# A change to a kernel

A Trainium2 kernel in raw Bass. Each change is traced through the code before it is run; then its result is given, and at the end why.

## The inputs

From the reference program:

~~~python
kernel_name = 'mk_sandwich_d1_jaxref_r8_67650f'
_drawn_inputs = setup_inputs
def setup_inputs(seed: int=0):
    np.random.seed(seed)
    _w = jnp.asarray
    def _L0_attn_setup():
        import jax, jax.numpy as jnp
        import numpy as np
        B, T, C = (4, 512, 256)
        key = jax.random.key(seed)
        k0, k1, k2, k3 = jax.random.split(key, 4)
        s = 0.02
        x = jax.random.normal(k0, (B, T, C), jnp.float32)
        W_act = jax.random.normal(k1, (C, 2 * C), jnp.float32) * s
        W_val = jax.random.normal(k2, (C, C), jnp.float32) * s
        W_rec = jax.random.normal(k3, (C, 2 * C), jnp.float32) * s
        return {'x': x, 'W_act': W_act, 'W_val': W_val, 'W_rec': W_rec}
    _L0_attn_in = _L0_attn_setup()
    def _L0_ffn_setup():
        import jax, jax.numpy as jnp
        import numpy as np
        B, S, H = (2, 64, 256)
        E, I, K = (64, 176, 6)
        NS = 2
        SH_I = I * NS
        key = jax.random.key(seed)
        ks = jax.random.split(key, 6)
        s = 0.02
        return {'hidden_states': jax.random.normal(ks[0], (B, S, H), jnp.float32), 'gate_w': jax.random.normal(ks[1], (E, H), jnp.float32) * s, 'experts_w1': jax.random.normal(ks[2], (E, I, H), jnp.float32) * s, 'experts_w2': jax.random.normal(ks[3], (E, H, I), jnp.float32) * s, 'shared_gate_up': jax.random.normal(ks[4], (2 * SH_I, H), jnp.float32) * s, 'shared_down': jax.random.normal(ks[5], (H, SH_I), jnp.float32) * s}
    _L0_ffn_in = _L0_ffn_setup()
    _d = {'L0_attn_x': _L0_attn_in['x'], 'L0_attn_W_act': _L0_attn_in['W_act'], 'L0_attn_W_val': _L0_attn_in['W_val'], 'L0_attn_W_rec': _L0_attn_in['W_rec'], 'L0_ffn_gate_w': _L0_ffn_in['gate_w'], 'L0_ffn_experts_w1': _L0_ffn_in['experts_w1'], 'L0_ffn_experts_w2': _L0_ffn_in['experts_w2'], 'L0_ffn_shared_gate_up': _L0_ffn_in['shared_gate_up'], 'L0_ffn_shared_down': _L0_ffn_in['shared_down']}
    _x0 = _d['L0_attn_x']
    _d['L0_attn_x'] = jax.random.normal(jax.random.fold_in(jax.random.key(seed), 1), (2, 512, 256), dtype=_x0.dtype)
    del _x0
    return _d
def setup_inputs(seed=0):
    import zlib
    import numpy as np
    out = dict(_drawn_inputs(seed))
    spreads = {}
    factors = {}
    for name, (base, spread) in spreads.items():
        noise = np.random.default_rng([zlib.crc32(name.encode()), seed]).standard_normal(out[name].shape)
        drawn = base * np.exp(spread * noise) if base else spread * noise
        out[name] = jnp.asarray(drawn.astype(out[name].dtype))
    for name, factor in factors.items():
        out[name] = (out[name] * factor).astype(out[name].dtype)
    return out
~~~

## The kernel

This version passes the check below. Parts that the changes do not touch are left out, as marked.

~~~python
from contextlib import ExitStack
import concourse.bass as bass
from concourse import mybir
F32 = mybir.dt.float32
BF16 = mybir.dt.bfloat16
I32 = mybir.dt.int32
U32 = mybir.dt.uint32
ALU = mybir.AluOpType
ACT = mybir.ActivationFunctionType
AX = mybir.AxisListType
P = 128
EPS = 1e-5
TOPK = 6
SLOTS = P
EXTRA = 2
ACCS = 4
def moe_block(nc, x, w_act, w_rec, w_val, gate, w12, w2b, sgu, sd_a, sd_b, out):
    NTOK, C = x.shape
    NT = NTOK // P
    B = 2
    T = NTOK // B
    TB = T // P
    KC = C // P
    E = gate.shape[2]
    I = (w12.shape[2] - C) // KC
    IR = I - P
    IS = sgu.shape[2] // 2
    SC = [(0, P), (P, P), (2 * P, IS - 2 * P)]
    NB = E + EXTRA
    RC = 6
    TRASH = P
    AHEAD = 8
    assert NT == 8 and KC == 2 and B == 2 and E % 8 == 0 and 0 < IR <= 64 and len(SC) == 3
    x_rows = nc.dram_tensor("x_rows", [NTOK + TRASH, C], F32).ap()
    acc_rows = [nc.dram_tensor(f"acc_rows{j}", [NTOK + TRASH, C], F32).ap() for j in range(ACCS)]
    with ExitStack() as ctx:
        def sb(name, shape, dt=F32):
            return ctx.enter_context(nc.sbuf_tensor(name, shape, dt))
        def sem(name):
            return ctx.enter_context(nc.semaphore(name))
        bank = [ctx.enter_context(nc.psum_tensor(f"bank{i}", [P, 512], F32)) for i in range(8)]
# ... lines 42 to 45 left out
        trash_no = sb("trash_no", [P, 1])
        zeros = sb("zeros", [P, C])
        half_one = sb("half_one", [P, 2])
        pace = sb("pace", [P, 1])
# ... lines 50 to 57 left out
        work = sb("work", [P, NT, C])
# ... lines 59 to 61 left out
        Z = zbuf[:].rearrange("p (m b t) -> p m b t", m=2, b=B)
        mag2 = sb("mag2", [P, B, T])
        prod = sb("prod", [P, 2, T])
        hidT = sb("hidT", [P, 3, NTOK])
        inv = sb("inv", [P, B, T])
        peak = sb("peak", [P, B, T])
        r4 = sb("r4", [P, NT, C])
# ... lines 69 to 93 left out
        before = sb("before", [P, E])
# ... lines 95 to 114 left out
        part = (work, work2, zbuf[:].rearrange("p (c d) -> p c d", c=NT),
                hidT[:, 0:2, :].rearrange("p k n -> p (k n)").rearrange("p (c d) -> p c d", c=NT))
# ... lines 117 to 122 left out
        w_in = {n: sem(f"in_{n}") for n in ("wact", "wrec", "wval", "gate", "sgu", "sda", "sdb")}
# ... lines 124 to 129 left out
        norm_dve = sem("norm_dve")
        norm_act = sem("norm_act")
# ... lines 132 to 135 left out
        z_th = sem("z_th")
        z_relu = sem("z_relu")
        z_sq = sem("z_sq")
        mag_done = sem("mag_done")
        pk = sem("pk")
        inv_act = sem("inv_act")
        newton = sem("newton")
        kv_done = sem("kv_done")
        r_ps = sem("r_ps")
        r_th = sem("r_th")
# ... lines 146 to 162 left out
        gu_mul = sem("gu_mul")
        dn_ps = sem("dn_ps")
        dn_cp = sem("dn_cp")
# ... lines 166 to 171 left out
        paced = sem("paced")
# ... lines 173 to 186 left out
        fin_in = [sem(f"fin_in{q}") for q in range(4)]
        sum_pool = sem("sum_pool")
# ... lines 189 to 200 left out
        TURN = 16
        HEAD = 10
        LOOPS = (NB - 8 - HEAD) // TURN
        TAIL = HEAD + TURN * LOOPS
        LAST = NB + 1
# ... lines 206 to 216 left out
        def acc_of(i, c):
            return acc_by_block[TURN * i + c] if isinstance(i, int) else c % ACCS
        def added(i, c):
            e = TURN * i + c
            return 16 * acc_by_block[:e].count(acc_by_block[e]) if isinstance(i, int) else 64 * i + 16 * (c // ACCS)
        def exists(i, c):
            return not isinstance(i, int) or 0 <= TURN * i + c < NB
        def has_table(i, c):
            return not isinstance(i, int) or TURN * i + c <= NB
        def later(i, c, n):
            return not isinstance(i, int) or TURN * i + c >= n
        block = ctx.enter_context(nc.Block())
        @block.sync
        def _(sp):
            xt = x.rearrange("(c p) d -> p c d", p=P)
            for k in range(4):
                sp.dma_start(x_sb[:, 2 * k:2 * k + 2, :], xt[:, 2 * k:2 * k + 2, :]).then_inc(x_in[k], 16)
            sp.dma_start(wact_sb[:], w_act).then_inc(w_in["wact"], 16)
            sp.dma_start(wrec_sb[:], w_rec).then_inc(w_in["wrec"], 16)
            sp.dma_start(wval_sb[:], w_val).then_inc(w_in["wval"], 16)
            sp.dma_start(gate_sb[:], gate).then_inc(w_in["gate"], 16)
            sp.dma_start(sgu_sb[:], sgu).then_inc(w_in["sgu"], 16)
            sp.dma_start(sda_sb[:], sd_a).then_inc(w_in["sda"], 16)
            sp.dma_start(sdb_sb[:], sd_b).then_inc(w_in["sdb"], 16)
            def rows_of(j, q):
                return acc_rows[j][2 * P * q:2 * P * q + 2 * P, :].rearrange("(c p) d -> p c d", p=P)
# ... lines 243 to 302 left out
        def _(pool):
# ... lines 304 to 327 left out
                      allow_small_or_imprecise_dtypes=True).then_inc(consts, 1)
            pool.iota(ext_e[:], [[0, EXTRA], [1, E]], base=0, channel_multiplier=0,
                      allow_small_or_imprecise_dtypes=True).then_inc(consts, 1)
            pool.wait_ge(z_sq, 4)
            pool.tensor_tensor(mag2[:, 1, :], sq[:, 0, 1, :], sq[:, 1, 1, :], ALU.add).then_inc(mag_done, 1)
            pool.wait_ge(inv_act, 2)
            pool.wait_ge(pk, 2)
            pool.tensor_tensor(mag2[:, 1, :], inv[:, 1, :], inv[:, 1, :], ALU.mult).then_inc(newton, 1)
            pool.wait_ge(newton, 1)
            pool.tensor_tensor(mag2[:, 1, :], mag2[:, 1, :], peak[:, 1, :], ALU.mult).then_inc(newton, 1)
            pool.wait_ge(newton, 2)
            pool.tensor_scalar(mag2[:, 1, :], mag2[:, 1, :], -0.5, 1.5, ALU.mult, ALU.add).then_inc(newton, 1)
            pool.wait_ge(newton, 3)
            pool.tensor_tensor(inv[:, 1, :], mag2[:, 1, :], inv[:, 1, :], ALU.mult).then_inc(newton, 1)
            pool.wait_ge(xrow_out, 48)
            for j in range(1, ACCS):
                pool.wait_ge(acc_init[j], 16 * (NT + 1))
            def await_gather(i, c):
                e = TURN * i + c
                pool.wait_ge(idx_done, 4 * i + c // 4 + 1)
                if later(i, c, 8):
                    pool.wait_ge(tx_ps, e - 7)
            def gather(c):
                pool.indirect_dma_start(xg[:, c % 8, :], None, x_rows, bass.IndirectOffsetOnAxis(
                    ap=gat_idx[:, (c // 4) % 4, c % 4:c % 4 + 1], axis=0)).then_inc(gath[c % 8], 16)
# ... lines 353 to 357 left out
            def scatter(i, c):
                pool.indirect_dma_start(acc_rows[acc_of(i, c)], bass.IndirectOffsetOnAxis(
                    ap=gat_idx[:, (c // 4) % 4, c % 4:c % 4 + 1], axis=0), yS[:, c % 8, :], None,
                    compute_op=ALU.add).then_inc(scat[acc_of(i, c)], 16)
            pool.memset(pace[:], 0.0).then_inc(paced, 1)
            for e in range(3):
                await_gather(0, e)
                gather(e)
            def step(i, c):
                if isinstance(i, int):
                    if exists(i, c + 4):
# ... lines 369 to 377 left out
                elif c % 2 == 0:
                    for u in (c, c + 1):
                        await_gather(i, u + 4)
                        await_scatter(i, u - 4)
                    pool.wait_ge(paced, TURN // 2 * i + (c - HEAD) // 2 + 1)
                    pool.tensor_tensor(pace[:, 0:1], trash_no[:], trash_no[:], ALU.add).then_inc(paced, 1)
                    for u in (c, c + 1):
                        gather(u + 4)
# ... lines 386 to 388 left out
            for q in range(4):
                cs = slice(2 * q, 2 * q + 2)
                pool.wait_ge(fin_in1[q], 16)
                pool.tensor_tensor(part[2][:, cs, :], part[2][:, cs, :], work2[:, cs, :], ALU.add).then_inc(sum_pool, 1)
            for k in range(2):
                cs = slice(2 * k, 2 * k + 2)
                pool.wait_ge((norm_dve, norm_act)[k], 14)
                pool.tensor_tensor(work[:, cs, :], work[:, cs, :], x_sb[:, cs, :], ALU.add).then_inc(fin_pool, 1)
        @block.scalar
        def _(act):
            def first_rsqrt(q, c0):
                act.wait_ge(var_done, q + 1)
                act.activation(rs0[:, c0:c0 + TB], ve[:, c0:c0 + TB], ACT.Abs_reciprocal_sqrt).then_inc(rs_act, 1)
            def normalise(q, dst, src, c0):
                act.wait_ge(rstd_done, q + 1)
                act.wait_ge(shift_done, q + 1)
                for c in (c0 + 2, c0 + 3):
                    act.activation(dst[:, c, :], src[:, c, :], ACT.Identity, bias=shift[:, c:c + 1],
                                   scale=rstd[:, c:c + 1]).then_inc(norm_act, 1)
            def gate_z(b):
                for m in range(2):
                    n = 2 * b + m
                    act.wait_ge(z_ps, n + 1)
                    act.activation(Z[:, m, b, :], bank[4 + n][:], ACT.Tanh, scale=0.5).then_inc(z_th, 1)
                    act.wait_ge(z_th, n + 1)
                    act.activation(Z[:, m, b, :], Z[:, m, b, :], ACT.Relu).then_inc(z_relu, 1)
                    act.wait_ge(z_relu, n + 1)
                    act.activation(sq[:, m, b, :], Z[:, m, b, :], ACT.Square, bias=half_one[:, 1:2]).then_inc(z_sq, 1)
            def first_inv(b):
                act.wait_ge(pk, b + 1)
                act.activation(inv[:, b, :], peak[:, b, :], ACT.Abs_reciprocal_sqrt).then_inc(inv_act, 1)
            def gate_r(k):
                rk = r4[:, 2 * k:2 * k + 2, :]
                act.wait_ge(r_ps, k + 1)
                act.activation(rk, bank[k][:].rearrange("p (c d) -> p c d", c=2), ACT.Tanh, scale=0.5).then_inc(r_th, 1)
                act.wait_ge(r_th, k + 1)
                act.activation(rk, rk, ACT.Relu).then_inc(r_relu, 1)
                act.wait_ge(r_relu, k + 1)
                act.activation(rk, rk, ACT.Square, scale=0.5, bias=half_one[:, 0:1]).then_inc(r_sq, 1)
                act.wait_ge(r_sq, k + 1)
                act.activation(rk, rk, ACT.Square).then_inc(r4_done, 1)
            def gate_silu(n):
                rows = SC[n % 3][1]
                act.wait_ge(gu_ps, n + 1)
                if n >= 2:
                    act.wait_ge(gu_mul, n - 1)
                act.activation(gsil[0:rows, n % 2, :], bank[2 * (n % 2)][0:rows, :], ACT.Silu).then_inc(gu_sil, 1)
            def copy_down(k):
                act.wait_ge(dn_ps, k + 1)
                act.activation(y_sh[:, 2 * k:2 * k + 2, :], dn_b[k][:].rearrange("p (c d) -> p c d", c=2),
                               ACT.Copy).then_inc(dn_cp, 1)
# ... lines 440 to 449 left out
            act.wait_ge(xnT_ps, 4)
            act.activation(xnT[:, 1, 1, 1:T + 1], bank[3][:], ACT.Copy).then_inc(xnT_act, 1)
            gate_z(1)
            gate_r(0)
            gate_r(1)
            first_inv(1)
            for b in range(B):
                first_rsqrt(2 + 2 * b, TB * b)
                normalise(2 + 2 * b, work, work, TB * b)
                if b == 1:
                    copy_down(0)
                first_rsqrt(3 + 2 * b, TB * b)
                normalise(3 + 2 * b, x2n, x_sb, TB * b)
                if b == 1:
                    copy_down(1)
                act.wait_ge(x2T_ps, 2 * b + 2)
                act.activation(x2nT[:, 1, T * b:T * b + T], x2T_b[b][1][:], ACT.Copy).then_inc(x2T_act, 1)
                if b == 0:
                    gate_r(2)
                    gate_r(3)
                    for n in range(3):
                        gate_silu(n)
            for h in range(2):
                cs = slice(TB * h, TB * h + TB)
                act.wait_ge(lg_sub, h + 1)
                act.activation(prob[:, cs, :], below[:, cs, 0:E], ACT.Exp).then_inc(lg_exp, 1)
            for n in range(3, 6):
                gate_silu(n)
            for k in range(2, 4):
                copy_down(k)
            left_over = []
            def step(i, c):
                s = TURN * i + c
                if exists(i, c + 1):
# ... lines 484 to 508 left out
                    act.activation(hS[:, 0, :], h_b[0][:, 0:I], ACT.Silu).then_inc(o_h, 1)
            for h in range(2):
                first_rsqrt(6 + h, TB * h)
                normalise(6 + h, work, work, TB * h)
        @block.tensor
        def _(pe):
            def turn(b, src, dst):
                for k in range(KC):
                    for j in range(TB):
                        mm = pe.transpose(dst[k][:, P * j:P * j + P], src[:, TB * b + j, P * k:P * k + P], ident[:])
                    yield mm
            def product_z(b):
                for m in range(2):
                    for k in range(2 * KC):
                        late = k // KC
                        mm = pe.matmul(bank[4 + 2 * b + m][:], wact_sb[:, k, m, :], xnT[:, k % KC, b, late:late + T],
                                       start=(k == 0), stop=(k == 2 * KC - 1))
                    mm.then_inc(z_ps, 1)
            def product_r(n):
                for c in (2 * n, 2 * n + 1):
                    b, j = c // TB, c % TB
                    for k in range(2 * KC):
                        at = P * j + k // KC
                        mm = pe.matmul(bank[n][:, C * (c % 2):C * (c % 2) + C], xnT[:, k % KC, b, at:at + P],
                                       wrec_sb[:, k, :], start=(k == 0), stop=(k == 2 * KC - 1))
                mm.then_inc(r_ps, 1)
            def product_v(b):
                for c in range(TB * b, TB * b + TB):
                    for m in range(2):
                        mm = pe.matmul(bank[4 + c // 2][:, C * (c % 2):C * (c % 2) + C],
                                       Z[:, m, b, P * (c % TB):P * (c % TB) + P], wval_sb[:, m, :],
                                       start=(m == 0), stop=(m == 1))
                    if c % 2:
                        mm.then_inc(v_ps, 1)
            def logits(b):
                for c in range(TB * b, TB * b + TB):
                    for k in range(KC):
                        mm = pe.matmul(bank[4][:, E * c:E * c + E], x2nT[:, k, P * c:P * c + P], gate_sb[:, k, :],
                                       start=(k == 0), stop=(k == KC - 1))
                mm.then_inc(lg_ps, 1)
            def down(k):
                for c in (2 * k, 2 * k + 1):
                    for j, (_, rows) in enumerate(SC):
                        w = sda_sb[:, j, :] if j < 2 else sdb_sb[:]
                        mm = pe.matmul(dn_b[k][:, C * (c % 2):C * (c % 2) + C],
                                       hidT[0:rows, j, P * c:P * c + P], w, start=(j == 0), stop=(j == 2))
                mm.then_inc(dn_ps, 1)
            def gate_up(n):
                half, (at, rows) = n // 3, SC[n % 3]
                if n == 0:
                    pe.wait_ge(w_in["sgu"], 16)
                if n >= 2:
                    pe.wait_ge(gu_mul, n - 1)
                for g in range(2):
                    for k in range(KC):
                        mm = pe.matmul(bank[2 * (n % 2) + g][0:rows, :], sgu_sb[:, k, IS * g + at:IS * g + at + rows],
                                       x2nT[:, k, T * half:T * half + T], start=(k == 0), stop=(k == KC - 1))
                mm.then_inc(gu_ps, 1)
            def tables(i, c):
                e = TURN * i + c
                pe.wait_ge(hit_done, 2 * e + 2)
                if c % 4 == 0 and later(i, c, 4):
                    pe.wait_ge(sum_done, 4 * i + c // 4)
                at = RC * (c % 4)
                for t in range(NT):
                    mm = pe.matmul(tab_b[:, at:at + RC], hit[:, c % 2, :, t], tslice[:, c % 2, t, :],
                                   start=(t == 0), stop=(t == NT - 1))
                mm.then_inc(tab_ps, 1)
# ... lines 577 to 579 left out
            for mm in turn(0, work, bank[0:2]):
                mm.then_inc(xnT_ps, 1)
            pe.wait_ge(w_in["wact"], 16)
            pe.wait_ge(xnT_act, 2)
            product_z(0)
            pe.wait_ge(norm_dve, 4)
            pe.wait_ge(norm_act, 4)
            for mm in turn(1, work, bank[2:4]):
                mm.then_inc(xnT_ps, 1)
            pe.wait_ge(xnT_dve, 1)
            pe.wait_ge(xnT_act, 3)
            product_z(1)
            pe.wait_ge(w_in["wrec"], 16)
            for n in range(3):
                product_r(n)
            pe.wait_ge(w_in["wval"], 16)
            pe.wait_ge(kv_done, 1)
            pe.wait_ge(z_th, 2)
            product_v(0)
            product_r(3)
            pe.wait_ge(r_th, 2)
            pe.wait_ge(norm_dve, 8)
            pe.wait_ge(norm_act, 8)
            for mm in turn(0, x2n, x2T_b[0]):
                mm.then_inc(x2T_ps, 1)
            pe.wait_ge(w_in["gate"], 16)
            pe.wait_ge(x2T_dve, 1)
            pe.wait_ge(x2T_act, 1)
            pe.wait_ge(y_mul, 2)
            logits(0)
            pe.wait_ge(r_th, 4)
            for n in range(3):
                gate_up(n)
            pe.wait_ge(kv_done, 2)
            pe.wait_ge(z_th, 4)
            product_v(1)
            pe.wait_ge(w_in["sda"], 16)
            pe.wait_ge(w_in["sdb"], 16)
            pe.wait_ge(gu_mul, 3)
            down(0)
            down(1)
            pe.wait_ge(norm_dve, 12)
            pe.wait_ge(norm_act, 12)
            pe.wait_ge(y_mul, 4)
            for mm in turn(1, x2n, x2T_b[1]):
                mm.then_inc(x2T_ps, 1)
            pe.wait_ge(x2T_dve, 2)
            pe.wait_ge(x2T_act, 2)
            pe.wait_ge(lg_sub, 1)
            logits(1)
            gate_up(3)
            pe.wait_ge(mask_done, 2)
            pe.matmul(bank[6][:], tri[:], mask[:].rearrange("p c e -> p (c e)"), start=True, stop=False)
            for t in range(1, NT):
                mm = pe.matmul(bank[6][:, E * t:], ones[:], mask[:, 0:NT - t, :].rearrange("p c e -> p (c e)"),
                               start=False, stop=(t == NT - 1))
            mm.then_inc(rank_ps, 1)
            pe.wait_ge(dn_cp, 2)
            gate_up(4)
            for t in range(NT):
                mm = pe.matmul(bank[7][:, 0:E], ones[:], mask[:, t, :], start=(t == 0), stop=(t == NT - 1))
            mm.then_inc(rank_ps, 1)
            for e in range(4):
                tables(0, e)
            gate_up(5)
            for e in range(4, 8):
                tables(0, e)
            pe.wait_ge(gu_mul, 6)
            down(2)
            down(3)
            pe.wait_ge(rank_read, 2)
            def hidden(dst, xTe, w):
                for k in range(KC):
                    mm = pe.matmul(dst, xTe[:, k, :], w[:, I * k:I * k + I], start=(k == 0), stop=(k == KC - 1))
                return mm
            def turn_hidden(dst, h):
                pe.transpose(dst[:, 0:P], h[:, 0:P], ident[:])
                return pe.transpose(dst[0:IR, P:2 * P], h[:, P:I], ident[:])
            def output(dst, hTe, w, wr):
                pe.matmul(dst, hTe[:, 0, :], w[:, KC * I:KC * I + C], start=True, stop=False)
                return pe.matmul(dst, hTe[0:IR, 1, :], wr, start=False, stop=True)
# ... lines 661 to 707 left out
        def _(dve):
            count = [0]
            def mark(ins):
                count[0] += 1
                ins.then_inc(d, 1)
            def settle():
                dve.wait_ge(d, count[0])
            def link(ins):
                mark(ins)
                settle()
            def stats_of(src, cs):
                for c in cs:
                    mark(dve.bn_stats(stats[:, c, :], src[:, c, :]))
                settle()
                for c in cs:
                    mark(dve.bn_aggr(mv[:, c, :], stats[:, c, :]))
            def variances(c0):
                settle()
                cs = slice(c0, c0 + TB)
                dve.tensor_scalar(ve[:, cs], mv[:, cs, 1], EPS, None, ALU.add).then_inc(var_done, 1)
            def sharpen(q, c0):
                cs = slice(c0, c0 + TB)
                dve.wait_ge(rs_act, q + 1)
                link(dve.scalar_tensor_tensor(nt0[:, cs], rs0[:, cs], -0.5, rs0[:, cs], ALU.mult, ALU.mult))
                link(dve.tensor_tensor(nt1[:, cs], nt0[:, cs], ve[:, cs], ALU.mult))
                dve.scalar_tensor_tensor(rstd[:, cs], nt1[:, cs], 1.5, rs0[:, cs], ALU.add, ALU.mult
                                         ).then_inc(rstd_done, 1)
                dve.wait_ge(rstd_done, q + 1)
                dve.scalar_tensor_tensor(shift[:, cs], mv[:, cs, 0], -1.0, rstd[:, cs], ALU.mult, ALU.mult
                                         ).then_inc(shift_done, 1)
            def normalise(q, dst, src, c0):
                for c in (c0, c0 + 1):
                    dve.tensor_scalar(dst[:, c, :], src[:, c, :], mv[:, c, 0:1], rstd[:, c:c + 1],
                                      ALU.subtract, ALU.mult).then_inc(norm_dve, 1)
            for b in range(B):
                for k in (2 * b, 2 * b + 1):
# ... lines 744 to 749 left out
            dve.tensor_copy(xnT[:, 0, 1, 1:T + 1], bank[2][:]).then_inc(xnT_dve, 1)
            def running_max(b):
                dve.wait_ge(mag_done, b + 1)
                dve.tensor_tensor_scan(peak[:, b, :], mag2[:, b, :], mag2[:, b, :], 0.0, ALU.max, ALU.max).then_inc(pk, 1)
            def scale_z(b):
                for m in range(2):
                    mark(dve.scalar_tensor_tensor(Z[:, m, b, :], Z[:, m, b, :], 1.0, inv[:, b, :], ALU.add, ALU.mult))
                settle()
            UP = (1, 2, 4, 8)
            assert T % (2 * UP[-1]) == 0
            def multiply(hi, lo):
                n = hi.shape[2]
                pr, pi = (prod[:, k, 0:2 * n].rearrange("p (m n) -> p m n", m=2) for k in range(2))
                mark(dve.tensor_tensor(pr, lo[:, 0:1].to_broadcast([P, 2, n]), hi, ALU.mult))
                link(dve.tensor_tensor(pi, lo[:, 1:2].to_broadcast([P, 2, n]), hi[:, ::-1], ALU.mult))
                mark(dve.tensor_tensor(hi[:, 0], pr[:, 0], pi[:, 0], ALU.subtract))
                link(dve.tensor_tensor(hi[:, 1], pr[:, 1], pi[:, 1], ALU.add))
            def level(b, first, dist):
                multiply(Z[:, :, b, first:T:2 * dist], Z[:, :, b, first - dist:T - dist:2 * dist])
            def scan_up(b):
                for dist in UP:
                    level(b, 2 * dist - 1, dist)
            def scan_blocks(b):
                step = 2 * UP[-1]
                dist = step
                while dist < T:
                    multiply(Z[:, :, b, step - 1 + dist:T:step], Z[:, :, b, step - 1:T - dist:step])
                    dist *= 2
            def gate_up(n):
                half, rows = n // 3, SC[n % 3][1]
                dve.wait_ge(gu_sil, n + 1)
                dve.tensor_tensor(hidT[0:rows, n % 3, T * half:T * half + T], gsil[0:rows, n % 2, :],
                                  bank[2 * (n % 2) + 1][0:rows, :], ALU.mult).then_inc(gu_mul, 1)
            def residual(b):
                c0 = TB * b
                for k in range(2 * b, 2 * b + 2):
                    dve.wait_ge(v_ps, k + 1)
                    dve.wait_ge(r4_done, k + 1)
                    dve.tensor_tensor(work[:, 2 * k:2 * k + 2, :], bank[4 + k][:].rearrange("p (c d) -> p c d", c=2),
                                      r4[:, 2 * k:2 * k + 2, :], ALU.mult).then_inc(y_mul, 1)
                    dve.wait_ge(y_mul, k + 1)
                    stats_of(work, (2 * k, 2 * k + 1))
                variances(c0)
                sharpen(2 + 2 * b, c0)
                normalise(2 + 2 * b, work, work, c0)
                for done, cs in ((norm_dve, slice(c0, c0 + 2)), (norm_act, slice(c0 + 2, c0 + 4))):
                    dve.wait_ge(done, 2 * (3 + 2 * b))
                    link(dve.tensor_tensor(x_sb[:, cs, :], x_sb[:, cs, :], work[:, cs, :], ALU.add))
                    stats_of(x_sb, (cs.start, cs.start + 1))
                variances(c0)
                sharpen(3 + 2 * b, c0)
                normalise(3 + 2 * b, x2n, x_sb, c0)
            def columns(b):
                dve.wait_ge(x2T_ps, 2 * b + 1)
                dve.tensor_copy(x2nT[:, 0, T * b:T * b + T], x2T_b[b][0][:]).then_inc(x2T_dve, 1)
            lg = bank[4][:].rearrange("p (c e) -> p c e", c=NT)
            tb = table[:, 0:E, :, :].rearrange("p e c n -> p c e n")
            def below_max(h):
                cs = slice(TB * h, TB * h + TB)
                dve.wait_ge(lg_ps, h + 1)
                link(dve.tensor_reduce(lmax[:, cs], lg[:, cs, :], AX.X, ALU.max))
                dve.wait_ge(consts, 17)
                dve.tensor_tensor(below[:, cs, 0:E], lg[:, cs, :], lmax[:, cs].unsqueeze(2).to_broadcast([P, TB, E]),
                                  ALU.subtract).then_inc(lg_sub, 1)
            def choose(h):
                cs = range(TB * h, TB * h + TB)
                dve.wait_ge(lg_sub, h + 1)
                for c in cs:
                    mark(dve.max(top8[:, c, :], below[:, c, :]))
                settle()
                for c in cs:
                    mark(dve.match_replace(left[:, c, :], top8[:, c, :], below[:, c, :], 4.0))
                settle()
                dve.tensor_scalar(mask[:, cs.start:cs.stop, :], left[:, cs.start:cs.stop, 0:E], 3.0, None, ALU.is_gt
                                  ).then_inc(mask_done, 1)
            def weigh(h):
                cs = slice(TB * h, TB * h + TB)
                dve.wait_ge(mask_done, h + 1)
                dve.wait_ge(lg_exp, h + 1)
                link(dve.tensor_tensor(cw[:, cs, :], prob[:, cs, :], mask[:, cs, :], ALU.mult))
                link(dve.tensor_reduce(wsum[:, cs], cw[:, cs, :], AX.X, ALU.add))
                link(dve.reciprocal(wnorm[:, cs], wsum[:, cs]))
                link(dve.tensor_tensor(cw[:, cs, :], cw[:, cs, :], wnorm[:, cs].unsqueeze(2).to_broadcast([P, TB, E]),
                                       ALU.mult))
                link(dve.tensor_copy(tb[:, cs, :, 3], cw[:, cs, :]))
                link(dve.tensor_tensor(left[:, cs, 0:E], cw[:, cs, :], tb[:, cs, :, 3], ALU.subtract))
                link(dve.tensor_copy(tb[:, cs, :, 4], left[:, cs, 0:E]))
                link(dve.tensor_tensor(tb[:, cs, :, 5], left[:, cs, 0:E], tb[:, cs, :, 4], ALU.subtract))
            dve.wait_ge(z_sq, 2)
            dve.tensor_tensor(mag2[:, 0, :], sq[:, 0, 0, :], sq[:, 1, 0, :], ALU.add).then_inc(mag_done, 1)
            running_max(0)
            dve.wait_ge(inv_act, 1)
            dve.wait_ge(pk, 1)
            link(dve.scalar_tensor_tensor(mag2[:, 0, :], inv[:, 0, :], -0.5, inv[:, 0, :], ALU.mult, ALU.mult))
            link(dve.tensor_tensor(mag2[:, 0, :], mag2[:, 0, :], peak[:, 0, :], ALU.mult))
            link(dve.scalar_tensor_tensor(inv[:, 0, :], mag2[:, 0, :], 1.5, inv[:, 0, :], ALU.add, ALU.mult))
            scale_z(0)
            scan_up(0)
            scan_blocks(0)
            for dist in UP[::-1]:
                level(0, 3 * dist - 1, dist)
            dve.tensor_copy(nt0[:, 0:1], nt0[:, 0:1]).then_inc(kv_done, 1)
            running_max(1)
            residual(0)
            columns(0)
            dve.wait_ge(newton, 4)
            scale_z(1)
            scan_up(1)
            scan_blocks(1)
            gate_up(0)
            for dist in UP[::-1]:
                level(1, 3 * dist - 1, dist)
                if dist == 2:
                    gate_up(1)
            dve.tensor_copy(nt0[:, 0:1], nt0[:, 0:1]).then_inc(kv_done, 1)
            gate_up(2)
            residual(1)
            below_max(0)
            columns(1)
            choose(0)
            weigh(0)
            below_max(1)
            choose(1)
            weigh(1)
# ... lines 874 to 879 left out
            def hits(i, c):
                e = TURN * i + c
                if later(i, c, 2):
                    dve.wait_ge(tab_ps, e - 1)
                dve.tensor_tensor(hit[:, c % 2], rank1[:, bass.ds(e, 1), :].to_broadcast([P, SLOTS, NT]), slot_no[:],
                                  ALU.is_equal).then_inc(hit_done, 1)
                dve.tensor_copy(tslice[:, c % 2], table[:, bass.ds(e, 1)].rearrange("p e c n -> p (e c) n")
                                ).then_inc(hit_done, 1)
            def sums(i, c):
                e, r = TURN * i + c, (c // 4) % 4
                dve.wait_ge(tab_ps, e + 1)
                if later(i, c, 16):
                    dve.wait_ge(tx_ps, e - 15)
                    dve.wait_ge(y_done, e - 15)
                    for u in range(c - c % 4 - 16, c - c % 4 - 12):
                        dve.wait_ge(scat[acc_of(i, u)], added(i, u) + 16)
                dve.tensor_reduce(slot_sum[:, r], tab_b[:, 0:4 * RC].rearrange(
                    "p (e q n) -> p e q n", e=4, q=2), AX.X, ALU.add).then_inc(sum_done, 1)
                dve.wait_ge(sum_done, 4 * i + c // 4 + 1)
                dve.tensor_scalar(gat_idx[:, r], slot_sum[:, r, :, 0], trash_no[:, 0:1], None, ALU.add
                                  ).then_inc(idx_done, 1)
# ... lines 901 to 906 left out
            dve.scalar_tensor_tensor(rank_f[:], bank[6][:].rearrange("p (c e) -> p c e", c=NT), 1.0, mask[:],
                                     ALU.add, ALU.mult).then_inc(rank_read, 1)
            dve.wait_ge(rank_ps, 2)
            dve.tensor_scalar(full_i[:], bank[7][:, 0:E], float(SLOTS - 1), None, ALU.add).then_inc(rank_read, 1)
            hits(0, 6)
            gate_up(5)
            hits(0, 7)
            sums(0, 7)
            left_over = []
            shape = [P, EXTRA, E]
            before_b, upto_b = before[:].unsqueeze(1).to_broadcast(shape), upto[:].unsqueeze(1).to_broadcast(shape)
            def count_blocks():
# ... lines 919 to 973 left out
            with dve.If(left_over[0]):
# ... lines 975 to 987 left out
                dve.wait_ge(o_cw, 5)
                dve.scalar_tensor_tensor(over_cw, rank_f[:], EXTRA + 1.5, cw[:], ALU.is_gt, ALU.mult).then_inc(o_y, 1)
                with dve.Fori(0, E) as e:
                    dve.wait_ge(o_y, e * NT + 1)
                    dve.wait_ge(o_ld, 32 * e + 32)
                    for c in range(NT):
# ... lines 994 to 998 left out
                        dve.scalar_tensor_tensor(work[:, c, :], y_b[0][:, 0:C], over_cw[:, c, bass.ds(e, 1)],
                                                 work[:, c, :], ALU.mult, ALU.add).then_inc(o_y, 1)
                dve.wait_ge(o_y, E * NT + 1)
            for h in range(2):
                for q in (2 * h, 2 * h + 1):
                    cs = slice(2 * q, 2 * q + 2)
                    dve.wait_ge(fin_in[q], 32)
                    link(dve.tensor_tensor(work[:, cs, :], work[:, cs, :], part[3][:, cs, :], ALU.add))
                    dve.wait_ge(sum_pool, q + 1)
                    link(dve.tensor_tensor(work[:, cs, :], work[:, cs, :], part[2][:, cs, :], ALU.add))
                    stats_of(work, (2 * q, 2 * q + 1))
                variances(TB * h)
            for h in range(2):
                sharpen(6 + h, TB * h)
                normalise(6 + h, work, work, TB * h)
            for k in (2, 3):
                cs = slice(2 * k, 2 * k + 2)
                dve.wait_ge((norm_dve, norm_act)[k - 2], 16)
                dve.tensor_tensor(work[:, cs, :], work[:, cs, :], x_sb[:, cs, :], ALU.add).then_inc(fin_dve, 1)
def kernel(L0_attn_x, L0_attn_W_act, L0_attn_W_val, L0_attn_W_rec, L0_ffn_gate_w, L0_ffn_experts_w1,
           L0_ffn_experts_w2, L0_ffn_shared_gate_up, L0_ffn_shared_down):
    import numpy as np
    import concourse.bacc as bacc
    from concourse.bass_utils import run_bass_kernel_spmd
    x = np.asarray(L0_attn_x)
    bx, tx, C = x.shape
    KC = C // P
    E, I, _ = L0_ffn_experts_w1.shape
    IS = L0_ffn_shared_down.shape[1]
    def by_k(w):
        w = np.asarray(w)
        return w.T.reshape(w.shape[1] // P, P, w.shape[0]).transpose(1, 0, 2)
    w_act = by_k(L0_attn_W_act).reshape(P, 2 * KC, C // 2, 2).transpose(0, 1, 3, 2)
    w_val = np.asarray(L0_attn_W_val).T.reshape(C // 2, 2, C)
    w1 = np.asarray(L0_ffn_experts_w1).transpose(0, 2, 1).reshape(E, KC, P, I).transpose(0, 2, 1, 3).reshape(E, P, KC * I)
    w2 = np.asarray(L0_ffn_experts_w2).transpose(0, 2, 1)
    sd = np.asarray(L0_ffn_shared_down).T
    arrays = {
        "x": x.reshape(bx * tx, C),
        "w_act": w_act,
        "w_rec": by_k(L0_attn_W_rec),
        "w_val": w_val,
        "gate": by_k(L0_ffn_gate_w),
        "w12": np.concatenate([w1, w2[:, 0:P, :]], axis=2),
        "w2b": w2[:, P:, :],
        "sgu": by_k(L0_ffn_shared_gate_up),
        "sd_a": sd[0:2 * P].reshape(2, P, C).transpose(1, 0, 2),
        "sd_b": sd[2 * P:],
    }
    arrays = {n: np.ascontiguousarray(a) for n, a in arrays.items()}
    nc = bacc.Bacc("TRN2", target_bir_lowering=False, num_devices=1)
    aps = {n: nc.dram_tensor(n, a.shape, F32, kind="ExternalInput").ap() for n, a in arrays.items()}
    out = nc.dram_tensor("out", (bx * tx, C), F32, kind="ExternalOutput").ap()
    moe_block(nc, out=out, **aps)
    r = run_bass_kernel_spmd(nc, [arrays], core_ids=[0])
    return r.results[0]["out"].reshape(bx, tx, C)
~~~

## The check

Each version is built for the chip and then run in the instruction-level simulator with its race detector on. The run must end, and the outputs must be finite and agree with the reference within bounds. A version can fail by a data race, a semaphore race, a deadlock, NaN or inf, wrong values, a read of memory that it has not written, or a refusal by the build. The simulator fills memory that was never written with NaN and refuses most reads of bytes that still belong to an earlier tile.

## Change 1, to the kernel above

~~~diff
--- before.py
+++ after.py
@@ -62,6 +62,7 @@
         Z = zbuf[:].rearrange("p (m b t) -> p m b t", m=2, b=B)
         mag2 = sb("mag2", [P, B, T])
         prod = sb("prod", [P, 2, T])
+        prod_pool = sb("prod_pool", [P, 2, T])
         hidT = sb("hidT", [P, 3, NTOK])
         inv = sb("inv", [P, B, T])
         peak = sb("peak", [P, B, T])
@@ -139,7 +140,8 @@
         mag_done = sem("mag_done")
         pk = sem("pk")
         inv_act = sem("inv_act")
-        newton = sem("newton")
+        pool_chain = sem("pool_chain")
+        up_done = sem("up_done")
         kv_done = sem("kv_done")
         r_ps = sem("r_ps")
         r_th = sem("r_th")
@@ -225,6 +227,13 @@
             return not isinstance(i, int) or TURN * i + c <= NB
         def later(i, c, n):
             return not isinstance(i, int) or TURN * i + c >= n
+        UP = (1, 2, 4, 8)
+        assert T % (2 * UP[-1]) == 0
+        def parts(scratch, n):
+            return tuple(scratch[:, k, 0:2 * n].rearrange("p (m n) -> p m n", m=2) for k in range(2))
+        def factors(b, first, dist, scratch):
+            n = (T - 1 - first) // (2 * dist) + 1
+            return Z[:, :, b, first:T:2 * dist], Z[:, :, b, first - dist:T - dist:2 * dist], parts(scratch, n)
         block = ctx.enter_context(nc.Block())
         @block.sync
         def _(sp):
@@ -328,17 +337,29 @@
                       allow_small_or_imprecise_dtypes=True).then_inc(consts, 1)
             pool.iota(ext_e[:], [[0, EXTRA], [1, E]], base=0, channel_multiplier=0,
                       allow_small_or_imprecise_dtypes=True).then_inc(consts, 1)
+            steps = [0]
+            def link(ins):
+                steps[0] += 1
+                ins.then_inc(pool_chain, 1)
+                pool.wait_ge(pool_chain, steps[0])
             pool.wait_ge(z_sq, 4)
             pool.tensor_tensor(mag2[:, 1, :], sq[:, 0, 1, :], sq[:, 1, 1, :], ALU.add).then_inc(mag_done, 1)
+            link(pool.tensor_scalar(Z[:, :, 1, :], Z[:, :, 1, :], 1.0, None, ALU.add))
             pool.wait_ge(inv_act, 2)
             pool.wait_ge(pk, 2)
-            pool.tensor_tensor(mag2[:, 1, :], inv[:, 1, :], inv[:, 1, :], ALU.mult).then_inc(newton, 1)
-            pool.wait_ge(newton, 1)
-            pool.tensor_tensor(mag2[:, 1, :], mag2[:, 1, :], peak[:, 1, :], ALU.mult).then_inc(newton, 1)
-            pool.wait_ge(newton, 2)
-            pool.tensor_scalar(mag2[:, 1, :], mag2[:, 1, :], -0.5, 1.5, ALU.mult, ALU.add).then_inc(newton, 1)
-            pool.wait_ge(newton, 3)
-            pool.tensor_tensor(inv[:, 1, :], mag2[:, 1, :], inv[:, 1, :], ALU.mult).then_inc(newton, 1)
+            link(pool.tensor_tensor(mag2[:, 1, :], inv[:, 1, :], inv[:, 1, :], ALU.mult))
+            link(pool.tensor_tensor(mag2[:, 1, :], mag2[:, 1, :], peak[:, 1, :], ALU.mult))
+            link(pool.tensor_scalar(mag2[:, 1, :], mag2[:, 1, :], -0.5, 1.5, ALU.mult, ALU.add))
+            link(pool.tensor_tensor(inv[:, 1, :], mag2[:, 1, :], inv[:, 1, :], ALU.mult))
+            link(pool.tensor_tensor(Z[:, :, 1, :], Z[:, :, 1, :], inv[:, 1:2, :].to_broadcast([P, 2, T]), ALU.mult))
+            for dist in UP:
+                hi, lo, (pr, pi) = factors(1, 2 * dist - 1, dist, prod_pool)
+                n = hi.shape[2]
+                link(pool.tensor_tensor(pr, lo[:, 0:1].to_broadcast([P, 2, n]), hi, ALU.mult))
+                link(pool.tensor_tensor(pi, lo[:, 1:2].to_broadcast([P, 2, n]), hi[:, ::-1], ALU.mult))
+                link(pool.tensor_tensor(hi[:, 0], pr[:, 0], pi[:, 0], ALU.subtract))
+                link(pool.tensor_tensor(hi[:, 1], pr[:, 1], pi[:, 1], ALU.add))
+            pool.memset(pace[:], 0.0).then_inc(up_done, 1)
             pool.wait_ge(xrow_out, 48)
             for j in range(1, ACCS):
                 pool.wait_ge(acc_init[j], 16 * (NT + 1))
@@ -359,7 +380,7 @@
                 pool.indirect_dma_start(acc_rows[acc_of(i, c)], bass.IndirectOffsetOnAxis(
                     ap=gat_idx[:, (c // 4) % 4, c % 4:c % 4 + 1], axis=0), yS[:, c % 8, :], None,
                     compute_op=ALU.add).then_inc(scat[acc_of(i, c)], 16)
-            pool.memset(pace[:], 0.0).then_inc(paced, 1)
+            pool.tensor_tensor(pace[:, 0:1], trash_no[:], trash_no[:], ALU.add).then_inc(paced, 1)
             for e in range(3):
                 await_gather(0, e)
                 gather(e)
@@ -392,17 +413,17 @@
                 pool.tensor_tensor(part[2][:, cs, :], part[2][:, cs, :], work2[:, cs, :], ALU.add).then_inc(sum_pool, 1)
             for k in range(2):
                 cs = slice(2 * k, 2 * k + 2)
-                pool.wait_ge((norm_dve, norm_act)[k], 14)
+                pool.wait_ge(norm_act, 14 + 2 * k)
                 pool.tensor_tensor(work[:, cs, :], work[:, cs, :], x_sb[:, cs, :], ALU.add).then_inc(fin_pool, 1)
         @block.scalar
         def _(act):
             def first_rsqrt(q, c0):
                 act.wait_ge(var_done, q + 1)
                 act.activation(rs0[:, c0:c0 + TB], ve[:, c0:c0 + TB], ACT.Abs_reciprocal_sqrt).then_inc(rs_act, 1)
-            def normalise(q, dst, src, c0):
+            def normalise(q, dst, src, c0, first=2):
                 act.wait_ge(rstd_done, q + 1)
                 act.wait_ge(shift_done, q + 1)
-                for c in (c0 + 2, c0 + 3):
+                for c in range(c0 + first, c0 + TB):
                     act.activation(dst[:, c, :], src[:, c, :], ACT.Identity, bias=shift[:, c:c + 1],
                                    scale=rstd[:, c:c + 1]).then_inc(norm_act, 1)
             def gate_z(b):
@@ -450,31 +471,31 @@
             act.wait_ge(xnT_ps, 4)
             act.activation(xnT[:, 1, 1, 1:T + 1], bank[3][:], ACT.Copy).then_inc(xnT_act, 1)
             gate_z(1)
+            first_inv(1)
             gate_r(0)
             gate_r(1)
-            first_inv(1)
             for b in range(B):
                 first_rsqrt(2 + 2 * b, TB * b)
                 normalise(2 + 2 * b, work, work, TB * b)
-                if b == 1:
-                    copy_down(0)
                 first_rsqrt(3 + 2 * b, TB * b)
                 normalise(3 + 2 * b, x2n, x_sb, TB * b)
-                if b == 1:
-                    copy_down(1)
                 act.wait_ge(x2T_ps, 2 * b + 2)
                 act.activation(x2nT[:, 1, T * b:T * b + T], x2T_b[b][1][:], ACT.Copy).then_inc(x2T_act, 1)
                 if b == 0:
                     gate_r(2)
                     gate_r(3)
-                    for n in range(3):
-                        gate_silu(n)
+                    gate_silu(0)
+            gate_silu(1)
+            gate_silu(2)
             for h in range(2):
                 cs = slice(TB * h, TB * h + TB)
                 act.wait_ge(lg_sub, h + 1)
                 act.activation(prob[:, cs, :], below[:, cs, 0:E], ACT.Exp).then_inc(lg_exp, 1)
-            for n in range(3, 6):
-                gate_silu(n)
+            copy_down(0)
+            gate_silu(3)
+            copy_down(1)
+            gate_silu(4)
+            gate_silu(5)
             for k in range(2, 4):
                 copy_down(k)
             left_over = []
@@ -509,7 +530,7 @@
                     act.activation(hS[:, 0, :], h_b[0][:, 0:I], ACT.Silu).then_inc(o_h, 1)
             for h in range(2):
                 first_rsqrt(6 + h, TB * h)
-                normalise(6 + h, work, work, TB * h)
+                normalise(6 + h, work, work, TB * h, first=2 * h)
         @block.tensor
         def _(pe):
             def turn(b, src, dst):
@@ -590,34 +611,31 @@
             pe.wait_ge(xnT_act, 3)
             product_z(1)
             pe.wait_ge(w_in["wrec"], 16)
-            for n in range(3):
-                product_r(n)
+            product_r(0)
+            product_r(1)
             pe.wait_ge(w_in["wval"], 16)
             pe.wait_ge(kv_done, 1)
             pe.wait_ge(z_th, 2)
             product_v(0)
+            product_r(2)
             product_r(3)
             pe.wait_ge(r_th, 2)
             pe.wait_ge(norm_dve, 8)
             pe.wait_ge(norm_act, 8)
             for mm in turn(0, x2n, x2T_b[0]):
                 mm.then_inc(x2T_ps, 1)
-            pe.wait_ge(w_in["gate"], 16)
             pe.wait_ge(x2T_dve, 1)
             pe.wait_ge(x2T_act, 1)
+            gate_up(0)
+            pe.wait_ge(kv_done, 2)
+            pe.wait_ge(z_th, 4)
+            product_v(1)
+            pe.wait_ge(w_in["gate"], 16)
             pe.wait_ge(y_mul, 2)
             logits(0)
             pe.wait_ge(r_th, 4)
-            for n in range(3):
-                gate_up(n)
-            pe.wait_ge(kv_done, 2)
-            pe.wait_ge(z_th, 4)
-            product_v(1)
-            pe.wait_ge(w_in["sda"], 16)
-            pe.wait_ge(w_in["sdb"], 16)
-            pe.wait_ge(gu_mul, 3)
-            down(0)
-            down(1)
+            gate_up(1)
+            gate_up(2)
             pe.wait_ge(norm_dve, 12)
             pe.wait_ge(norm_act, 12)
             pe.wait_ge(y_mul, 4)
@@ -627,6 +645,10 @@
             pe.wait_ge(x2T_act, 2)
             pe.wait_ge(lg_sub, 1)
             logits(1)
+            pe.wait_ge(w_in["sda"], 16)
+            pe.wait_ge(w_in["sdb"], 16)
+            pe.wait_ge(gu_mul, 3)
+            down(0)
             gate_up(3)
             pe.wait_ge(mask_done, 2)
             pe.matmul(bank[6][:], tri[:], mask[:].rearrange("p c e -> p (c e)"), start=True, stop=False)
@@ -634,16 +656,18 @@
                 mm = pe.matmul(bank[6][:, E * t:], ones[:], mask[:, 0:NT - t, :].rearrange("p c e -> p (c e)"),
                                start=False, stop=(t == NT - 1))
             mm.then_inc(rank_ps, 1)
-            pe.wait_ge(dn_cp, 2)
-            gate_up(4)
             for t in range(NT):
                 mm = pe.matmul(bank[7][:, 0:E], ones[:], mask[:, t, :], start=(t == 0), stop=(t == NT - 1))
             mm.then_inc(rank_ps, 1)
+            down(1)
+            pe.wait_ge(dn_cp, 1)
             for e in range(4):
                 tables(0, e)
-            gate_up(5)
+            pe.wait_ge(dn_cp, 2)
+            gate_up(4)
             for e in range(4, 8):
                 tables(0, e)
+            gate_up(5)
             pe.wait_ge(gu_mul, 6)
             down(2)
             down(3)
@@ -751,29 +775,21 @@
             def running_max(b):
                 dve.wait_ge(mag_done, b + 1)
                 dve.tensor_tensor_scan(peak[:, b, :], mag2[:, b, :], mag2[:, b, :], 0.0, ALU.max, ALU.max).then_inc(pk, 1)
-            def scale_z(b):
-                for m in range(2):
-                    mark(dve.scalar_tensor_tensor(Z[:, m, b, :], Z[:, m, b, :], 1.0, inv[:, b, :], ALU.add, ALU.mult))
-                settle()
-            UP = (1, 2, 4, 8)
-            assert T % (2 * UP[-1]) == 0
-            def multiply(hi, lo):
+            def multiply(hi, lo, room):
                 n = hi.shape[2]
-                pr, pi = (prod[:, k, 0:2 * n].rearrange("p (m n) -> p m n", m=2) for k in range(2))
+                pr, pi = room
                 mark(dve.tensor_tensor(pr, lo[:, 0:1].to_broadcast([P, 2, n]), hi, ALU.mult))
                 link(dve.tensor_tensor(pi, lo[:, 1:2].to_broadcast([P, 2, n]), hi[:, ::-1], ALU.mult))
                 mark(dve.tensor_tensor(hi[:, 0], pr[:, 0], pi[:, 0], ALU.subtract))
                 link(dve.tensor_tensor(hi[:, 1], pr[:, 1], pi[:, 1], ALU.add))
             def level(b, first, dist):
-                multiply(Z[:, :, b, first:T:2 * dist], Z[:, :, b, first - dist:T - dist:2 * dist])
-            def scan_up(b):
-                for dist in UP:
-                    level(b, 2 * dist - 1, dist)
+                multiply(*factors(b, first, dist, prod))
             def scan_blocks(b):
                 step = 2 * UP[-1]
                 dist = step
                 while dist < T:
-                    multiply(Z[:, :, b, step - 1 + dist:T:step], Z[:, :, b, step - 1:T - dist:step])
+                    multiply(Z[:, :, b, step - 1 + dist:T:step], Z[:, :, b, step - 1:T - dist:step],
+                             parts(prod, (T - dist) // step))
                     dist *= 2
             def gate_up(n):
                 half, rows = n // 3, SC[n % 3][1]
@@ -843,30 +859,31 @@
             link(dve.scalar_tensor_tensor(mag2[:, 0, :], inv[:, 0, :], -0.5, inv[:, 0, :], ALU.mult, ALU.mult))
             link(dve.tensor_tensor(mag2[:, 0, :], mag2[:, 0, :], peak[:, 0, :], ALU.mult))
             link(dve.scalar_tensor_tensor(inv[:, 0, :], mag2[:, 0, :], 1.5, inv[:, 0, :], ALU.add, ALU.mult))
-            scale_z(0)
-            scan_up(0)
+            for m in range(2):
+                mark(dve.scalar_tensor_tensor(Z[:, m, 0, :], Z[:, m, 0, :], 1.0, inv[:, 0, :], ALU.add, ALU.mult))
+            settle()
+            for dist in UP:
+                level(0, 2 * dist - 1, dist)
             scan_blocks(0)
+            running_max(1)
             for dist in UP[::-1]:
                 level(0, 3 * dist - 1, dist)
             dve.tensor_copy(nt0[:, 0:1], nt0[:, 0:1]).then_inc(kv_done, 1)
-            running_max(1)
             residual(0)
             columns(0)
-            dve.wait_ge(newton, 4)
-            scale_z(1)
-            scan_up(1)
+            dve.wait_ge(up_done, 1)
             scan_blocks(1)
-            gate_up(0)
             for dist in UP[::-1]:
+                if dist == 2:
+                    gate_up(0)
                 level(1, 3 * dist - 1, dist)
-                if dist == 2:
-                    gate_up(1)
             dve.tensor_copy(nt0[:, 0:1], nt0[:, 0:1]).then_inc(kv_done, 1)
-            gate_up(2)
             residual(1)
             below_max(0)
             columns(1)
             choose(0)
+            gate_up(1)
+            gate_up(2)
             weigh(0)
             below_max(1)
             choose(1)
@@ -909,9 +926,9 @@
             dve.wait_ge(rank_ps, 2)
             dve.tensor_scalar(full_i[:], bank[7][:, 0:E], float(SLOTS - 1), None, ALU.add).then_inc(rank_read, 1)
             hits(0, 6)
-            gate_up(5)
             hits(0, 7)
             sums(0, 7)
+            gate_up(5)
             left_over = []
             shape = [P, EXTRA, E]
             before_b, upto_b = before[:].unsqueeze(1).to_broadcast(shape), upto[:].unsqueeze(1).to_broadcast(shape)
@@ -999,21 +1016,23 @@
                         dve.scalar_tensor_tensor(work[:, c, :], y_b[0][:, 0:C], over_cw[:, c, bass.ds(e, 1)],
                                                  work[:, c, :], ALU.mult, ALU.add).then_inc(o_y, 1)
                 dve.wait_ge(o_y, E * NT + 1)
-            for h in range(2):
-                for q in (2 * h, 2 * h + 1):
-                    cs = slice(2 * q, 2 * q + 2)
-                    dve.wait_ge(fin_in[q], 32)
-                    link(dve.tensor_tensor(work[:, cs, :], work[:, cs, :], part[3][:, cs, :], ALU.add))
-                    dve.wait_ge(sum_pool, q + 1)
-                    link(dve.tensor_tensor(work[:, cs, :], work[:, cs, :], part[2][:, cs, :], ALU.add))
-                    stats_of(work, (2 * q, 2 * q + 1))
-                variances(TB * h)
-            for h in range(2):
-                sharpen(6 + h, TB * h)
-                normalise(6 + h, work, work, TB * h)
+            for q in range(4):
+                cs = slice(2 * q, 2 * q + 2)
+                dve.wait_ge(fin_in[q], 32)
+                link(dve.tensor_tensor(work[:, cs, :], work[:, cs, :], part[3][:, cs, :], ALU.add))
+                dve.wait_ge(sum_pool, q + 1)
+                link(dve.tensor_tensor(work[:, cs, :], work[:, cs, :], part[2][:, cs, :], ALU.add))
+                stats_of(work, (2 * q, 2 * q + 1))
+                if q == 1:
+                    variances(0)
+                elif q == 2:
+                    sharpen(6, 0)
+            variances(TB)
+            sharpen(7, TB)
+            normalise(7, work, work, TB)
             for k in (2, 3):
                 cs = slice(2 * k, 2 * k + 2)
-                dve.wait_ge((norm_dve, norm_act)[k - 2], 16)
+                dve.wait_ge((norm_dve, norm_act)[k - 2], (14, 18)[k - 2])
                 dve.tensor_tensor(work[:, cs, :], work[:, cs, :], x_sb[:, cs, :], ALU.add).then_inc(fin_dve, 1)
 def kernel(L0_attn_x, L0_attn_W_act, L0_attn_W_val, L0_attn_W_rec, L0_ffn_gate_w, L0_ffn_experts_w1,
            L0_ffn_experts_w2, L0_ffn_shared_gate_up, L0_ffn_shared_down):
~~~

### Trace

1. Hunks in order.
- New SBUF `prod_pool` [128, 2, 512] fp32.
- Semaphore `newton` replaced by `pool_chain` and `up_done`.
- `UP`, `parts`, `factors` become shared helpers.
- Pool: `link` on `pool_chain`; takes over +1, scaling and up-sweep of `Z[:, :, 1, :]`; `memset(pace)` increments `up_done`.
- Pool: the first `paced` increment moves onto `tensor_tensor(pace[:, 0:1], trash_no, trash_no)`.
- Pool tail: waits `norm_act` at `14 + 2 * k`.
- ACT: `normalise` gains `first`; `first_inv(1)` earlier; `copy_down(0,1)` and `gate_silu(1,2)` later; final `first=2 * h`.
- PE: `product_r(2)`, `gate_up(0..5)`, `product_v(1)`, `logits(0)`, `down(0,1)` and the `dn_cp` waits reordered; banks 0 to 7.
- DVE: `scale_z`, `scan_up` removed; `multiply` takes `room`; `running_max(1)` earlier; waits `up_done`; `gate_up` moved; tail rewritten.

2. Shapes in `factors`. With T=512, dist=1, first=1: n=(511-1)//2+1=256, matching `1:512:2`; `parts` takes 0:512 of a 512 row. Down-sweep dist=8, first=23: n=488//16+1=31; hi 23..503 and lo 15..495 both have 31. Dist=1, first=2: n=255, both 255. `scan_blocks` dist=16: (512-16)//16=31, hi 31..511 has 31; dist=256: 16, hi 271..511 has 16. All agree. `prod_pool` adds 4 KiB per partition, and `pr`, `pi` are written before the subtract and add read them. Pool's new operands are all SBUF.

3. Pool chain on `Z[:, :, 1, :]`. ACT's last access is the Square that increments `z_sq`; `pool.wait_ge(z_sq, 4)` precedes the +1. `inv[:, 1, :]` is read after `inv_act` 2, and `mag2[:, 1, :]` is overwritten after `pk` 2, so the scan has finished reading it. `inv_act` 2 needs `pk` 2, from `running_max(1)`, which needs only `mag_done` 2 from Pool's earlier add: no cycle. Every later Pool op is followed by its `pool_chain` wait. The value is (Z+1)*inv, as in `scale_z`. The memset issues after the last link's wait, so `up_done` 1 means the sweep is complete, and DVE's `scan_blocks(1)` waits on it.

4. `pace`. It is now written by `pool.memset(pace[:], 0.0).then_inc(up_done, 1)` and again by `pool.tensor_tensor(pace[:, 0:1], trash_no[:], trash_no[:], ALU.add).then_inc(paced, 1)`. The shape is [128, 1], so these are the same 4 bytes on every partition. Does anything order the second write after the first completes? Between them Pool has `wait_ge(xrow_out, 48)` and `wait_ge(acc_init[j], 16 * (NT + 1))` for j=1..3, and no wait on `up_done`. In the passing code, the printed writes of `pace` are chained: the memset increments `paced`, and the loop's write stands behind `pool.wait_ge(paced, ...)`. The new pair has no such direct wait. The Trainium skill, GPSIMD Engine Reference, says completion gates only what waits on the instruction's semaphore and does not hold back the next Pool instruction.

5. An indirect order for step 4? `up_done` is observed only by DVE, before `scan_blocks(1)`. If `xrow_out` reaching 48 includes a DMA that waited for `normalise(5, x2n, x_sb, 4)`, the chain memset, `up_done`, DVE, `norm_dve`, DMA, `xrow_out`, Pool orders the writes. The printed position of that wait supports this: it guards gathers from `x_rows`, which hold [NTOK + TRASH, C] rows, and 48 is three DMAs. The incrementing lines are left out, so the chain is not shown. `x2n` half 1 is produced in `residual(1)`, after `dve.wait_ge(up_done, 1)`, and gathers at `await_gather(0, 0)` wait only `idx_done`. Step 4 is therefore open rather than a proven race, and both writes come from the same core per partition.

6. Banks 0 and 1 at `gate_up(0)`. It writes banks 0 and 1 after `r_th` 2 (ACT's reads of `product_r(0,1)`), and after `x2T_dve` 1 and `x2T_act` 1, which cover `x2T_b[0]` wherever it lies. The wait `r_th` 4 now follows it, but that guards banks 2 and 3, and it still precedes `gate_up(1)`. Closed by `pe.wait_ge(r_th, 2)`.

7. Turn 1 against pending gate banks. PE now runs `gate_up(1)` into banks 2, 3, then `gate_up(2)`, which has `pe.wait_ge(gu_mul, n - 1)` = 1, into banks 0, 1, then `turn(1, x2n, x2T_b[1])` behind `norm_dve` 12, `norm_act` 12, `y_mul` 4. The removed `pe.wait_ge(gu_mul, 3)` used to precede this turn. DVE's `gate_up(1)` and `gate_up(2)` now read banks 3 and 1 after `columns(1)`, and ACT's `gate_silu(1,2)` read banks 2 and 0 after the `x2T_b[1][1]` copy. So banks 0 to 3 are all live during turn 1. Bank 4 holds `logits(0)`, read by `below_max(0)`, and the turn has no `lg_sub` wait before it. The definition of `x2T_b` is left out. The kept wait `y_mul` 4 frees banks 6 and 7 from `product_v(1)`, which fits a destination among banks 5 to 7; then nothing collides.

8. `logits(0)` and `product_v(1)`. `logits(0)` writes bank 4 after `y_mul` 2. `product_v(1)` writes banks 6, 7 after `z_th` 4 and, earlier in PE order, the x2T copy waits. `logits(1)` stands behind `lg_sub` 1. Covered.

9. `down` and `dn_b`, whose definition is left out. Old order: `down(0)`, `down(1)`, `gate_up(3)` (banks 2, 3) with no `dn_cp` wait, then `dn_cp` 2 before `gate_up(4)` (banks 0, 1). That does not by itself place `dn_b[0]`, `dn_b[1]`, since the old `x2T_act` 2 already covered both `copy_down`s, but they are likely off banks 2, 3. New `down(0)` follows `gu_mul` 3, which covers reads of banks 0 to 3 for n=0..2. `down(1)` reads only columns 256..512 of `hidT`, half 0, complete at `gu_mul` 3. `gate_up(4)` still follows `dn_cp` 2. The first `tables` follow `dn_cp` 1.

10. Deadlock. PE `gate_up(2)` needs `gu_mul` 1: DVE `gate_up(0)` needs `gu_sil` 1; ACT reaches `gate_silu(0)` after `gate_r(2,3)`, fed by `product_r(2,3)`, already issued. `product_v(1)` needs `kv_done` 2, which follows DVE `gate_up(0)`, fed by PE `gate_up(0)` issued earlier. ACT `gate_silu(2)` needs `gu_mul` 1 only; the Exp needs `lg_sub` 2, from `logits(1)`, needing `columns(1)` and the copy preceding `gate_silu(1)`. `down(0)` needs `gu_mul` 3, after `choose(0)`. ACT `copy_down(1)` needs `down(1)`, behind `mask_done` 2, independent of ACT beyond Exp 0. `tables(4..7)` now follow `gate_up(4)` and precede `gate_up(5)`; DVE runs `sums(0, 7)` before `gate_up(5)`, matching. DVE lines 874 to 879 and 901 to 906 are left out; `gate_up(4)` on PE needs `gu_mul` 3 only.

11. Tail counts. Before the tail both counters stand at 12. ACT h=0 writes c=0..3 (13 to 16), h=1 writes c=6,7 (17, 18). DVE writes c=4,5 (`norm_dve` 14). Pool k=0 waits 14 for tiles 0,1; k=1 waits 16 for tiles 2,3. DVE k=2 waits `norm_dve` 14, k=3 `norm_act` 18. `variances(TB)` settles before `sharpen(7, TB)`; `sharpen(6, 0)` reads `mv[:, 0:4]`, settled by `variances(0)`. `var_done` 7, 8 and `rstd_done` 7, 8 keep their order.

12. Weighing. No fault is certain from printed lines. The riskiest new access is the second write of `pace`, closed only through `pool.wait_ge(xrow_out, 48)`; next is turn 1 without `gu_mul` 3, closed by `pe.wait_ge(y_mul, 4)` if its banks are 5 to 7. A data race is the likeliest failure; a pass is forecast narrowly.

Verdict before the run: it passes the check (chance of passing: 57 in 100).

### Result

The version passed the check.

## Why change 1 passed

A near version deadlocked:

~~~text
DeadlockException: Deadlock detected!
simulate(): machine quiescent with 52 timeline(s) still parked — deadlock:
  core 0 I-110: parked on SemWait { wait: SyncWait { sync_type: semaphore, id: 153, ant_name: Some("dn_cp"), wait_mode: sem_ge_imm, wait_value: Some(4), wait_reg: None }, receive_overhead_ns: 0 }
  core 0 I-1642: parked on SemWait { wait: SyncWait { sync_type: semaphore, id: 159, ant_name: Some("hit_done"), wait_mode: sem_ge_imm, wait_value: Some(16), wait_reg: None }, receive_overhead_ns: 29 }
[cut]
~~~

From that version to this one:

~~~diff
--- before.py
+++ after.py
@@ -927,7 +927,7 @@
             dve.tensor_scalar(full_i[:], bank[7][:, 0:E], float(SLOTS - 1), None, ALU.add).then_inc(rank_read, 1)
             hits(0, 6)
-            gate_up(5)
             hits(0, 7)
             sums(0, 7)
+            gate_up(5)
             left_over = []
             shape = [P, EXTRA, E]
~~~

The most fragile place was the reordering of PE's `gate_up(5)`. Before the change PE issued it ahead of `tables(0, e)` for e = 4..7; now it comes after them, so DVE's order must follow.

The near version kept DVE's `gate_up(5)` before `hits(0, 7)`. The cycle, from the code: DVE `gate_up(5)` waits `gu_sil` 6; ACT `gate_silu(5)` waits `gu_ps` 6; PE `gate_up(5)` stands behind `tables(0, 7)`, whose `pe.wait_ge(hit_done, 2 * e + 2)` is 16; `hits` adds two per block, so increments 15 and 16 come from `hits(0, 7)`, behind DVE's blocked `gate_up(5)`. The message shows I-1642 parked on `hit_done` 16, the semaphore and count of that PE wait. I-110, parked on `dn_cp` 4, is downstream: `copy_down(3)` needs `down(3)`, after `gu_mul` 6.

The original kernel had the same DVE lines, protected by PE issuing `gate_up(5)` before those tables. This version moves DVE's `gate_up(5)` after `hits(0, 7)` and `sums(0, 7)`, which need only `tab_ps` 6 and 8.

The rule comes from the code: a `wait_ge` holds everything behind it on its engine, so waits across engines must form no cycle. The pass settles nothing about the chip; the two `pace` writes on hardware are not run.

The trace in hindsight. No step's conclusion is shown false, but step 10 says "only" wrongly twice. Step 10 checked the deciding order, "DVE runs `sums(0, 7)` before `gate_up(5)`, matching", but never named `hit_done` 16 or `hits(0, 7)`, and step 12 left this risk unranked. Step 10 said PE `gate_up(4)` needs `gu_mul` 3 only, though it also stands behind the printed `dn_cp` 2, and that ACT `gate_silu(2)` needs `gu_mul` 1 only, though it also waits `gu_ps` 3. Both slips were harmless.

Steps 5, 7 and 9 rested on left-out lines: the increments of `xrow_out`, and the banks of `x2T_b` and `dn_b`; step 10 flagged omitted DVE lines. The result shows that the simulator flagged neither the two `pace` writes nor the second `turn` without `gu_mul` 3. It does not confirm the guessed `xrow_out` chain or the guessed banks.

To carry over. When a change moves a producer later on one engine (PE's `gate_up(5)` behind `tables`), follow each wait it now stands behind to its incrementing instruction, with the count. Check that this instruction is not queued behind the consumer of the moved producer on another engine.
